# A change to a kernel

A Trainium2 kernel in Tile for eight cores. Each change is traced through the code before it is run; then its result is given, and at the end why.

## The inputs

From the reference program:

~~~python
kernel_name = 'mk_xattn_ffn_d1_seqx_r4_57e658'
~~~

The reference program's inputs, by name, type and shape, before any split over the cores:

~~~text
x: bfloat16 [4, 512, 256]
ctx_1024: bfloat16 [4, 1601, 256]
L0_xattn_Wq: bfloat16 [256, 256]
L0_xattn_bq: bfloat16 [256]
L0_xattn_Wk: bfloat16 [256, 256]
L0_xattn_bk: bfloat16 [256]
L0_xattn_Wv: bfloat16 [256, 256]
L0_xattn_bv: bfloat16 [256]
L0_xattn_Wo: bfloat16 [256, 256]
L0_xattn_bo: bfloat16 [256]
L0_ffn_gate_w: bfloat16 [8, 256]
L0_ffn_w_up: bfloat16 [8, 768, 256]
L0_ffn_w_down: bfloat16 [8, 256, 384]
L0_ffn_sg_gate: bfloat16 [384, 256]
L0_ffn_sg_up: bfloat16 [384, 256]
L0_ffn_sg_down: bfloat16 [256, 384]
~~~

## The kernel

This version passes the check below.

~~~python
from concourse import bass, mybir
from concourse.masks import make_identity
F32 = mybir.dt.float32
BF = mybir.dt.bfloat16
I32 = mybir.dt.int32
ACTF = mybir.ActivationFunctionType
ALU = mybir.AluOpType
def input_shard_spec():
    b = ("core_a", "core_b")
    return {"x": (b, None, None), "ctx_1024": (b, None, None)}
def kernel(tc, ins, outs):
    nc = tc.nc
    out = outs[0]
    x_d = ins["x"]
    ctx_d = ins["ctx_1024"]
    import contextlib
    with contextlib.ExitStack() as st:
        cst = st.enter_context(tc.sbuf_pool(name="cst", bufs=1))
        wk = st.enter_context(tc.sbuf_pool(name="wk", bufs=2))
        hp = st.enter_context(tc.sbuf_pool(name="hp", bufs=3))
        po = st.enter_context(tc.psum_pool(name="po", bufs=1))
        pa = contextlib.ExitStack()
        ps = pa.enter_context(tc.psum_pool(name="ps", bufs=3))
        ET = mybir.EngineType
        startup = contextlib.ExitStack()
        startup.enter_context(tc.manual_schedule(engines={ET.Pool, ET.PE, ET.DVE, ET.Activation}))
        warm = cst.tile([128, 512], BF, name="warm")
        nc.vector.memset(warm[:], 0.0)
        par_v = nc.vector.snap(nc.vector.partition_id() & 1)
        xa = cst.tile([128, 2, 2, 256], BF, name="xa")
        nc.sync.dma_start(out=xa[:], in_=x_d[0].rearrange("(t p two) d -> p t two d", t=2, p=128, two=2))
        ctxT = cst.tile([128, 2, 512], BF, name="ctxT")
        wnat = {}
        def load_w(n, eng):
            t = cst.tile([128, 2, 256], BF, name="nat" + n)
            eng.dma_start(out=t[:], in_=ins["L0_xattn_" + n].rearrange("(c p) d -> p c d", p=128))
            wnat[n] = t
        load_w("Wk", nc.sync)
        load_w("Wq", nc.sync)
        load_w("Wv", nc.sync)
        nc.sync.dma_start_transpose(out=ctxT[:], in_=ctx_d[0, 0:512, :])
        bqkv = cst.tile([128, 3, 2], BF, name="bqkv")
        bo_bc = cst.tile([128, 256], BF, name="bo_bc")
        gate_n = cst.tile([8, 256], BF, name="gate_n")
        WoT = cst.tile([128, 2, 256], BF, name="WoT")
        nc.sync.dma_start_transpose(out=WoT[:], in_=ins["L0_xattn_Wo"][:, :])
        nc.sync.dma_start(out=bo_bc[:], in_=ins["L0_xattn_bo"][None, :].to_broadcast([128, 256]))
        nc.sync.dma_start(out=gate_n[:], in_=ins["L0_ffn_gate_w"][:, :])
        def load_b(i, n):
            nc.gpsimd.dma_start(out=bqkv[:, i, :], in_=ins["L0_xattn_" + n].rearrange("(c p) -> p c", p=128))
        acw = cst.tile([128, 1], F32, name="acw")
        nc.vector.memset(acw[:], 0.0)
        nc.scalar.activation(out=acw[:], in_=acw[:], func=ACTF.Exp)
        hm = cst.tile([128, 8], F32, name="hm")
        nc.gpsimd.memset(hm[:], 1.0)
        nc.gpsimd.affine_select(out=hm[:], in_=hm[:], compare_op=ALU.is_ge, fill=0.0, base=0,
                                pattern=[[-16, 8]], channel_multiplier=1)
        nc.gpsimd.affine_select(out=hm[:], in_=hm[:], compare_op=ALU.is_ge, fill=0.0, base=15,
                                pattern=[[16, 8]], channel_multiplier=-1)
        hmB = cst.tile([128, 8, 128], BF, name="hmB")
        nc.vector.tensor_copy(out=hmB[:], in_=hm[:].unsqueeze(2).to_broadcast([128, 8, 128]))
        ident = cst.tile([128, 128], BF, name="ident")
        make_identity(nc, ident[:])
        mhalf = cst.tile([128, 2], F32, name="mhalf")
        nc.gpsimd.memset(mhalf[:], -0.5)
        load_b(0, "bk")
        load_b(1, "bq")
        M01 = cst.tile([128, 2, 64], BF, name="M01")
        nc.gpsimd.memset(M01[:], 1.0)
        nc.gpsimd.affine_select(out=M01[:], in_=M01[:], compare_op=ALU.is_ge, fill=0.0, base=0,
                                pattern=[[1, 2], [2, 64]], channel_multiplier=-1)
        PT = [cst.tile([128, 16, 256], BF, name="PT0"), cst.tile([128, 16, 512], BF, name="PT1")]
        V1 = cst.tile([128, 4, 16, 17], BF, name="V1")
        nc.vector.memset(V1[:, :, :, 16:17], 1.0)
        wg, wu, wd = [], [], []
        guT = cst.tile([128, 2, 384], BF, name="sgT")
        uuT = cst.tile([128, 2, 384], BF, name="suT")
        ddT = cst.tile([128, 3, 256], BF, name="sdT")
        nc.sync.dma_start_transpose(out=guT[:], in_=ins["L0_ffn_sg_gate"][:, :])
        nc.sync.dma_start_transpose(out=uuT[:], in_=ins["L0_ffn_sg_up"][:, :])
        nc.sync.dma_start_transpose(out=ddT[:], in_=ins["L0_ffn_sg_down"][:, :])
        wg.append(guT[:, :, :]); wu.append(uuT[:, :, :]); wd.append(ddT[:, :, :])
        upv = ins["L0_ffn_w_up"].rearrange("e r d -> (e r) d")
        dnv = ins["L0_ffn_w_down"].rearrange("e r d -> (e r) d")
        for e in range(0, 8, 2):
            upT = cst.tile([128, 2, 1536], BF, name=f"upT{e}")
            dnT = cst.tile([128, 3, 512], BF, name=f"dnT{e}")
            nc.sync.dma_start_transpose(out=upT[:], in_=upv[e * 768:(e + 2) * 768, :])
            nc.sync.dma_start_transpose(out=dnT[:], in_=dnv[e * 256:(e + 2) * 256, :])
            for k in range(2):
                wg.append(upT[:, :, k * 768:k * 768 + 384])
                wu.append(upT[:, :, k * 768 + 384:k * 768 + 768])
                wd.append(dnT[:, :, k * 256:(k + 1) * 256])
        def layernorm(src, dst, tag):
            mv = wk.tile([128, 2], F32, name="mv", tag="mv" + tag)
            st6 = wk.tile([128, 6], F32, name="st", tag="st" + tag)
            nc.vector.bn_stats(out=st6[:], in_=src)
            yield
            nc.vector.bn_aggr(out=mv[:], in_=st6[:])
            ve = wk.tile([128, 1], F32, name="ve", tag="ve" + tag)
            nc.vector.tensor_scalar(out=ve[:], in0=mv[:, 1:2], scalar1=1e-5, scalar2=None, op0=ALU.add)
            rstd = wk.tile([128, 1], F32, name="rstd", tag="rs" + tag)
            nc.gpsimd.tensor_tensor(out=rstd[:], in0=ve[:], in1=mhalf[:, 0:1], op=ALU.pow)
            yield
            nc.vector.tensor_scalar(out=dst, in0=src, scalar1=mv[:, 0:1], scalar2=rstd[:],
                                    op0=ALU.subtract, op1=ALU.mult)
            yield
        pw = ps.tile([128, 512], F32, name="pw", tag="s")
        def fill(n):
            for _ in range(n):
                nc.tensor.matmul(pw[:], warm[:, 0:128], warm[:], start=True, stop=True)
        WT = {"Wo": WoT}
        def wtrans(n, eng):
            p = ps.tile([128, 2, 256], BF, name="ptr", tag="s")
            for c in range(2):
                for o in range(2):
                    nc.tensor.transpose(p[:, c, o * 128:(o + 1) * 128], wnat[n][:, o, c * 128:(c + 1) * 128], ident[:])
            t = cst.tile([128, 2, 256], BF, name="T" + n)
            if eng is nc.scalar:
                nc.scalar.copy(out=t[:], in_=p[:])
            else:
                nc.vector.tensor_copy(out=t[:], in_=p[:])
            WT[n] = t
        KT = cst.tile([128, 2, 512], BF, name="KT")
        QTs = cst.tile([128, 2, 2, 128], BF, name="QTs")
        QTm = cst.tile([128, 2, 2, 8, 128], BF, name="QTm")
        b32 = cst.tile([128, 2, 2], F32, name="b32")
        def kproj(o):
            p = ps.tile([128, 512], F32, name="pk", tag="s")
            for c in range(2):
                nc.tensor.matmul(p[:], WT["Wk"][:, c, o * 128:(o + 1) * 128], ctxT[:, c, :], start=c == 0, stop=c == 1)
            nc.scalar.activation(out=KT[:, o, :], in_=p[:], func=ACTF.Identity, bias=b32[:, 0, o:o + 1])
        v_t = {}
        def vevac(kt2, eng):
            (eng.copy if eng is nc.scalar else eng.tensor_copy)(
                out=V1[:, 2 * kt2:2 * kt2 + 2, :, 0:16], in_=v_t[kt2][:].rearrange("p k (h d) -> p k h d", h=16))
        def vproj(kt2):
            p = (po if kt2 else ps).tile([128, 2, 256], F32, name="pv", tag="m" if kt2 else "s")
            for k in range(2):
                kt = kt2 * 2 + k
                for c in range(2):
                    nc.tensor.matmul(p[:, k, :], ctxT[:, c, kt * 128:(kt + 1) * 128], WT["Wv"][:, c, :], start=c == 0, stop=c == 1)
            v_t[kt2] = p
        xn = cst.tile([128, 2, 256], BF, name="xn")
        xnT = cst.tile([128, 2, 2, 128], BF, name="xnT")
        xsel = [xa[:, t, bass.ds(par_v, 1), :][:, 0, :] for t in range(2)]
        pq = [None, None]
        def xtrans(t):
            p = (po if t else ps).tile([128, 2, 128], BF, name="pxt", tag="m" if t else "s")
            for c in range(2):
                nc.tensor.transpose(p[:, c, :], xn[:, t, c * 128:(c + 1) * 128], ident[:])
            nc.vector.tensor_copy(out=xnT[:, t, :, :], in_=p[:])
        def qproj(t):
            pq[t] = (po if t else ps).tile([128, 2, 128], F32, name="pq", tag="m" if t else "s")
            for o in range(2):
                for c in range(2):
                    nc.tensor.matmul(pq[t][:, o, :], WT["Wq"][:, c, o * 128:(o + 1) * 128], xnT[:, t, c, :], start=c == 0, stop=c == 1)
        def qs(t, o):
            nc.vector.tensor_scalar(out=QTs[:, t, o, :], in0=pq[t][:, o, :], scalar1=b32[:, 1, o:o + 1], scalar2=0.25,
                                    op0=ALU.add, op1=ALU.mult)
        def qm(t, o, m0):
            nc.vector.tensor_tensor(out=QTm[:, t, o, m0:m0 + 4, :], in0=QTs[:, t, o, None, :].to_broadcast([128, 4, 128]),
                                    in1=hmB[:, m0:m0 + 4, :], op=ALU.mult)
        fill(4)
        pw = ps.tile([128, 512], F32, name="pw2", tag="s")
        fill(2)
        ln0 = layernorm(xsel[0], xn[:, 0, :], "a0")
        ln1 = layernorm(xsel[1], xn[:, 1, :], "a1")
        next(ln0)
        next(ln0)
        load_b(2, "bv")
        wtrans("Wk", nc.vector)
        wtrans("Wq", nc.scalar)
        next(ln0)
        next(ln1)
        wtrans("Wv", nc.scalar)
        xtrans(0)
        next(ln1)
        nc.vector.tensor_copy(out=b32[:], in_=bqkv[:, 0:2, :])
        kproj(0)
        qproj(0)
        qs(0, 0)
        qs(0, 1)
        qm(0, 0, 0)
        kproj(1)
        nc.gpsimd.memset(PT[0][:, :, 0:64], 0.0)
        par_p = nc.gpsimd.snap(nc.gpsimd.partition_id() & 1)
        bvT = cst.tile([128, 2, 128], BF, name="bvT")
        nc.gpsimd.tensor_copy(out=bvT[:], in_=bqkv[:, 2, :].unsqueeze(2).to_broadcast([128, 2, 128]))
        nc.gpsimd.memset(PT[1][:, :, 0:64], 0.0)
        xb = cst.tile([128, 2, 256], F32, name="xb")
        for t in range(2):
            nc.gpsimd.tensor_tensor(out=xb[:, t, :], in0=xa[:, t, bass.ds(par_p, 1), :][:, 0, :], in1=bo_bc[:], op=ALU.add)
        o_ps = [None, None]
        s_t = {}
        def korder(t):
            return [1, 0] if t == 0 else [3, 2, 0, 1]
        def heads(t, i):
            return slice(4 * i, 4 * i + 4) if t == 0 else slice(2 * i, 2 * i + 2)
        def scores(t, i):
            s = ps.tile([128, 2, 512], F32, name="s", tag="s")
            s_t[t, i] = s
            for n, kt in enumerate(korder(t)):
                lo = 64 if n == 0 else 0
                c0, c1 = max(0, 128 * n - 64), 128 * n + 64
                for g in range(2):
                    h = (4 * i + 2 * g) if t == 0 else 2 * i + g
                    c, m = h // 8, h % 8
                    lhs = KT[:, c, kt * 128:(kt + 1) * 128]
                    if t == 0:
                        nc.tensor.matmul(s[:, g, 0:384].rearrange("p (h q) -> p h q", h=2)[:, :, c0:c1], lhs,
                                         QTm[:, 0, c, m:m + 2, lo:128], start=True, stop=True)
                    else:
                        nc.tensor.matmul(s[:, g, c0:c1], lhs, QTm[:, 1, c, m, lo:128], start=True, stop=True)
        def soft(t, i):
            s = s_t.pop((t, i))
            P = PT[t][:, heads(t, i), :]
            if t == 0:
                nc.scalar.activation(out=P[:, :, 64:256].rearrange("p (g h) q -> p g h q", g=2),
                                     in_=s[:, :, 0:384].rearrange("p g (h q) -> p g h q", h=2), func=ACTF.Exp)
            else:
                nc.scalar.activation(out=P[:, :, 64:512], in_=s[:, :, 0:448], func=ACTF.Exp)
            D = P[:, :, 64:192].rearrange("p h (b q) -> p h b q", b=2)
            (nc.gpsimd if t else nc.vector).tensor_tensor(out=D, in0=D, in1=M[:, None, None, :].to_broadcast([128, 4 - 2 * t, 2, 64]),
                                                          op=ALU.mult)
        def pv(t, i):
            ko = korder(t)
            for h in range(16)[heads(t, i)]:
                for n, kt in enumerate(ko):
                    nc.tensor.matmul(o_ps[t][:, h, :], PT[t][:, h, 128 * n:128 * n + 128], V1[:, kt, h, :],
                                     start=n == 0, stop=n == len(ko) - 1)
        x1 = [None, None]
        xT = [None, None]
        xh = [None, None]
        xs = [None, None]
        gT = cst.tile([128, 2, 8], BF, name="gT")
        def gate_trans():
            p = po.tile([128, 2, 8], BF, name="pg", tag="m")
            for c in range(2):
                nc.tensor.transpose(p[:, c, :], gate_n[:, c * 128:(c + 1) * 128], ident[0:8, 0:8])
            nc.vector.tensor_scalar(out=gT[:], in0=p[:], scalar1=-1.0, scalar2=None, op0=ALU.mult)
        safe = cst.tile([128, 2], BF, name="safe")
        def post(t, On=None):
            if On is None:
                o = o_ps[t]
                r = wk.tile([128, 16], F32, name="r", tag=f"r{t}")
                nc.vector.reciprocal(out=r[:], in_=o[:, :, 16])
                yield "r"
                On = wk.tile([128, 16, 16], BF, name="On", tag=f"On{t}")
                nc.vector.tensor_tensor(out=On[:], in0=o[:, :, 0:16], in1=r[:].unsqueeze(2).to_broadcast([128, 16, 16]), op=ALU.mult)
                ge = wk.tile([128, 16], F32, name="ge", tag=f"ge{t}")
                nc.vector.tensor_scalar(out=ge[:], in0=r[:], scalar1=1e-25, scalar2=None, op0=ALU.is_ge)
                nc.vector.scalar_tensor_tensor(out=ge[:], in0=r[:], scalar=1e25, in1=ge[:], op0=ALU.is_le, op1=ALU.mult,
                                               accum_out=safe[:, t:t + 1])
                yield "On"
            p = po.tile([128, 2, 128], BF, name="pOT", tag="m")
            Of = On[:].rearrange("p h d -> p (h d)")
            for c in range(2):
                nc.tensor.transpose(p[:, c, :], Of[:, c * 128:(c + 1) * 128], ident[:])
            OT = wk.tile([128, 2, 128], BF, name="OT", tag=f"OT{t}")
            nc.vector.tensor_copy(out=OT[:], in_=p[:])
            yield "OT"
            p = po.tile([128, 256], F32, name="pwo", tag="m")
            for c in range(2):
                nc.tensor.matmul(p[:], bvT[:, c, :], WT["Wo"][:, c, :], start=c == 0, stop=False)
            for c in range(2):
                nc.tensor.matmul(p[:], OT[:, c, :], WT["Wo"][:, c, :], start=False, stop=c == 1)
            x1[t] = cst.tile([128, 256], F32, name=f"x1_{t}")
            nc.vector.tensor_tensor(out=x1[t][:], in0=p[:], in1=xb[:, t, :], op=ALU.add)
            yield "x1"
            x2 = cst.tile([128, 256], BF, name=f"x2_{t}")
            ln = layernorm(x1[t][:], x2[:], f"b{t}")
            next(ln)
            yield "bn"
            next(ln)
            yield "aggr"
            next(ln)
            yield "x2"
            p = po.tile([128, 2, 128], BF, name="px2", tag="m")
            for c in range(2):
                nc.tensor.transpose(p[:, c, :], x2[:, c * 128:(c + 1) * 128], ident[:])
            xT[t] = cst.tile([128, 2, 128], BF, name=f"xT{t}")
            xh[t] = cst.tile([128, 2, 128], BF, name=f"xh{t}")
            nc.vector.tensor_copy(out=xT[t][:], in_=p[:])
            yield "xT"
            nc.vector.tensor_scalar(out=xh[t][:], in0=xT[t][:], scalar1=0.5, scalar2=None, op0=ALU.mult)
            yield "xh"
            p = po.tile([128, 8], F32, name="plg", tag="m")
            for c in range(2):
                nc.tensor.matmul(p[:], xT[t][:, c, :], gT[:, c, :], start=c == 0, stop=c == 1)
            mx = wk.tile([128, 8], F32, name="mx", tag=f"mx{t}")
            nc.vector.max(out=mx[:], in_=p[:])
            ex = wk.tile([128, 8], F32, name="ex", tag=f"ex{t}")
            nc.scalar.activation(out=ex[:], in_=p[:], func=ACTF.Exp, bias=mx[:, 7:8], scale=-1.0)
            yield "max"
            em = wk.tile([128, 8], F32, name="em", tag=f"em{t}")
            sm = wk.tile([128, 1], F32, name="sm", tag=f"sm{t}")
            nc.vector.scalar_tensor_tensor(out=em[:], in0=p[:], scalar=mx[:, 6:7], in1=ex[:], op0=ALU.is_le, op1=ALU.mult,
                                           accum_out=sm[:])
            rs = wk.tile([128, 1], F32, name="rsm", tag=f"rsm{t}")
            nc.vector.reciprocal(out=rs[:], in_=sm[:])
            yield "em"
            comb = wk.tile([128, 8], F32, name="comb", tag=f"cb{t}")
            nc.vector.tensor_scalar(out=comb[:], in0=em[:], scalar1=rs[:], scalar2=0.5, op0=ALU.mult, op1=ALU.mult)
            yield "comb"
            D = wk.tile([128, 8, 128], BF, name="D", tag=f"D{t}")
            xs[t] = cst.tile([128, 2, 8, 128], BF, name=f"xs{t}")
            for q in range(2):
                for e in range(4 * q, 4 * q + 4):
                    nc.vector.tensor_scalar(out=D[:, e, :], in0=ident[:], scalar1=comb[:, e:e + 1], scalar2=None, op0=ALU.mult)
                yield "D"
                for c in range(2):
                    p = pf.tile([128, 512], F32, name="pxs", tag="gu")
                    nc.tensor.matmul(p[:], x2[:, c * 128:(c + 1) * 128],
                                     D[:, 4 * q:4 * q + 4, :].rearrange("p e q -> p (e q)"), start=True, stop=True)
                    ov = xs[t][:, c, 4 * q:4 * q + 4, :].rearrange("p e q -> p (e q)")
                    if c == 1 or t == 0:
                        nc.vector.tensor_copy(out=ov, in_=p[:])
                    else:
                        nc.scalar.copy(out=ov, in_=p[:])
                yield "xs"
        y_all = cst.tile([128, 2, 256], BF, name="y_all")
        y_ps = [None, None]
        h_t = {}
        g_t = {}
        def gu(t, e):
            ss = [pf.tile([128, 512], F32, name="ff", tag="gu") for b in range(2)]
            for b, (w, rhs) in enumerate(((wg[e], xT[t][:]), (wu[e], xh[t][:] if e == 0 else xs[t][:, :, e - 1, :]))):
                for h in range(3):
                    for c in range(2):
                        nc.tensor.matmul(ss[b][:, h * 128:(h + 1) * 128], w[:, c, h * 128:(h + 1) * 128], rhs[:, c, :],
                                         start=c == 0, stop=c == 1)
            th = hp.tile([128, 384], BF, name="th", tag="th")
            nc.scalar.activation(out=th[:], in_=ss[0][:, 0:384], func=ACTF.Tanh, scale=0.5)
            ub = hp.tile([128, 384], BF, name="ub", tag="ub")
            nc.scalar.copy(out=ub[:], in_=ss[1][:, 0:384])
            g_t[t, e] = ss[0], th, ub
        def glu1(t, e):
            g, th, ub = g_t.pop((t, e))
            a = hp.tile([128, 384], BF, name="a", tag="a")
            nc.vector.scalar_tensor_tensor(out=a[:], in0=th[:], scalar=1.0, in1=g[:, 0:384], op0=ALU.add, op1=ALU.mult)
            g_t[t, e] = a, ub
        def glu2(t, e):
            a, ub = g_t.pop((t, e))
            hh = hp.tile([128, 384], BF, name="hh", tag="hh")
            nc.vector.tensor_tensor(out=hh[:], in0=a[:], in1=ub[:], op=ALU.mult)
            h_t[t, e] = hh
        def down(t, e):
            if e == 0:
                y_ps[t] = po.tile([128, 256], F32, name="y", tag="oy")
            hh = h_t.pop((t, e))
            for h in range(3):
                nc.tensor.matmul(y_ps[t][:], hh[:, h * 128:(h + 1) * 128], wd[e][:, h, :],
                                 start=e == 0 and h == 0, stop=e == 8 and h == 2)
            if e == 8:
                nc.vector.tensor_tensor(out=y_all[:, t, :], in0=y_ps[t][:], in1=x1[t][:], op=ALU.add)
        ones = cst.tile([128, 2], BF, name="ones")
        nc.gpsimd.memset(ones[:], 1.0)
        def count_safe():
            p = po.tile([1, 2], F32, name="pcnt", tag="m")
            nc.tensor.matmul(p[:], ones[:, 0:1], safe[:], start=True, stop=True)
            n_safe = cst.tile([1, 1], I32, name="n_safe")
            with nc.allow_low_precision("counts"):
                nc.vector.reduce_sum(out=n_safe[:], in_=p[:], axis=mybir.AxisListType.X)
            return nc.values_load(n_safe[0:1, 0:1], engines=[ET.PE, ET.DVE, ET.Activation, ET.Pool], min_val=0, max_val=6000)
        def exact_attention(t):
            nk = 256 * (t + 1)
            am = cst.tile([128, 2, 512], F32, name="am")
            nc.gpsimd.memset(am[:], 0.0)
            nc.gpsimd.affine_select(out=am[:], in_=am[:], compare_op=ALU.is_ge, fill=-3e38, base=256 * t,
                                    pattern=[[1, 2], [-1, 512]], channel_multiplier=2)
            On = wk.tile([128, 16, 16], BF, name="On", tag=f"On{t}")
            for h in range(16):
                c, m = h // 8, h % 8
                p = pf.tile([128, 512], F32, name="es", tag="gu")
                nc.tensor.matmul(p[:, 0:nk], QTm[:, t, c, m, :], KT[:, c, 0:nk], start=True, stop=True)
                sm = wk.tile([128, 512], F32, name="sm_", tag="esm")
                nc.vector.tensor_tensor(out=sm[:, 0:nk], in0=p[:, 0:nk], in1=am[:, bass.ds(par_v, 1), 0:nk][:, 0, :], op=ALU.add)
                mx = wk.tile([128, 2], F32, name="emx", tag="emx")
                nc.vector.reduce_max(out=mx[:, 0:1], in_=sm[:, 0:nk], axis=mybir.AxisListType.X)
                nc.vector.tensor_scalar(out=mx[:, 1:2], in0=mx[:, 0:1], scalar1=-1.0, scalar2=None, op0=ALU.mult)
                P = wk.tile([128, 512], BF, name="eP", tag="eP")
                rs = wk.tile([128, 2], F32, name="ers", tag="ers")
                nc.scalar.activation(out=P[:, 0:nk], in_=sm[:, 0:nk], func=ACTF.Exp, bias=mx[:, 1:2], accum_out=rs[:, 0:1])
                p = pf.tile([128, 512], BF, name="ept", tag="gu")
                for kt in range(nk // 128):
                    nc.tensor.transpose(p[:, kt * 128:(kt + 1) * 128], P[:, kt * 128:(kt + 1) * 128], ident[:])
                eT = wk.tile([128, 512], BF, name="eT", tag="eT")
                nc.vector.tensor_copy(out=eT[:, 0:nk], in_=p[:, 0:nk])
                p = pf.tile([128, 16], F32, name="eo", tag="gu")
                for kt in range(nk // 128):
                    nc.tensor.matmul(p[:], eT[:, kt * 128:(kt + 1) * 128], V1[:, kt, h, 0:16], start=kt == 0, stop=kt == nk // 128 - 1)
                nc.vector.reciprocal(out=rs[:, 1:2], in_=rs[:, 0:1])
                nc.vector.tensor_scalar(out=On[:, h, :], in0=p[:], scalar1=rs[:, 1:2], scalar2=None, op0=ALU.mult)
            return On
        def step(g):
            if g is not None:
                next(g, None)
        steps = [(0, i) for i in range(4)] + [(1, i) for i in range(8)]
        N = len(steps)
        posts = [None, None]
        def upto(g, *names):
            for name in names:
                while next(g) != name:
                    pass
        def upto(g, *names):
            for name in names:
                while next(g) != name:
                    pass
        scores(0, 0)
        next(ln1)
        qm(0, 0, 4)
        scores(0, 1)
        vproj(0)
        qm(0, 1, 0)
        xtrans(1)
        scores(0, 2)
        M = cst.tile([128, 64], BF, name="M")
        nc.vector.tensor_copy(out=M[:], in_=M01[:, bass.ds(par_v, 1), :])
        units = [(t, e) for t in range(2) for e in range(9)]
        o_ps[0] = po.tile([128, 16, 17], F32, name="o0", tag="oy")
        for n, (t, i) in enumerate(steps):
            early, late = {4: (None, "On"), 5: ("OT", "x1"), 6: ("bn", "aggr"), 7: ("x2", "xT"), 8: ("xh", "max"),
                           9: ("comb", "D"), 10: ("xs", "D"), 11: ("xs", None)}.get(n, (None, None))
            if n < N - 3:
                soft(t, i)
            if n == 0:
                qm(0, 1, 4)
                qproj(1)
                vevac(0, nc.scalar)
                scores(*steps[3])
                qs(1, 0)
                qs(1, 1)
                qm(1, 0, 0)
            elif n + 3 < N:
                if early:
                    upto(posts[0], early)
                scores(*steps[n + 3])
            elif early:
                upto(posts[0], early)
            if n == 1:
                qm(1, 0, 4)
                vproj(1)
            if n == 2:
                gate_trans()
            if n == 4:
                vevac(1, nc.scalar)
            if n in (3, 4):
                qm(1, 1, 4 * (n - 3))
            if n == N - 4:
                for k in range(N - 3, N):
                    soft(*steps[k])
                pa.close()
                pf = st.enter_context(tc.psum_pool(name="pf", bufs=6, reuse_waits="tile"))
            if n == N - 3:
                gu(*units[0])
            k = n - 1 if n < 5 else n - 2
            if k >= 0 and n != 5:
                if steps[k] == (1, 0):
                    o_ps[1] = po.tile([128, 16, 17], F32, name="o1", tag="oy")
                pv(*steps[k])
            if n == 4:
                posts[0] = post(0)
            if late:
                upto(posts[0], late)
        glu1(*units[0])
        pv(*steps[N - 2])
        gu(*units[1])
        pv(*steps[N - 1])
        posts[1] = post(1)
        upto(posts[1], "On")
        glu1(*units[1])
        glu2(*units[0])
        plan = (("OT", "x1"), ("bn", "aggr"), ("x2", None), ("xT", "xh"), ("max", None), ("em", "comb"), ("D", None), ("xs", "D"), ("xs", None))
        U = len(units)
        for n in range(U):
            A, B = plan[n] if n < len(plan) else (None, None)
            if n + 2 < U:
                gu(*units[n + 2])
                glu1(*units[n + 2])
            if A:
                upto(posts[1], A)
            down(*units[n])
            if n + 1 < U:
                glu2(*units[n + 1])
            if B:
                upto(posts[1], B)
            if n == 12:
                n_ok = count_safe()
        with tc.If(n_ok < 5096, preferred_fallthrough_block=False):
            for t in range(2):
                for _ in post(t, exact_attention(t)):
                    pass
                for e in range(9):
                    gu(t, e)
                    glu1(t, e)
                    glu2(t, e)
                    down(t, e)
        st.enter_context(startup)
        every = cst.tile([128, 8, 512], BF, name="every")
        with tc.collective(replica_groups=[list(range(8))], shared_outs=[every[:]], sems=1) as cc:
            (recv,) = cc.sems
            inc = cc.remote_dma_broadcast_einops(every[:], y_all[:].rearrange("p t d -> p (t d)"), remote_sem=recv,
                                                 repeat="R p f -> S p R f")
            cc.wait_inc(recv, inc, acquire=[every[:]])
        for r in range(8):
            ov = out[r // 2].rearrange("(t p two) d -> two p t d", t=2, p=128, two=2)
            nc.sync.dma_start(out=ov[r % 2], in_=every[:, r, :].rearrange("p (t d) -> p t d", t=2))
~~~

## The check

Each version is built for the chip and then run in the instruction-level simulator with its race detector on. The run must end, and the outputs must be finite and agree with the reference within bounds. A version can fail by a data race, a semaphore race, a deadlock, NaN or inf, wrong values, a read of memory that it has not written, or a refusal by the build. The simulator fills memory that was never written with NaN and refuses most reads of bytes that still belong to an earlier tile. Tile gives a tile its slot at its first write; tiles of one tag take their slots in the order in which the code first writes them, while other ready work may be reordered; a deadlock over slots is found when the kernel is built.

## Change 1, to the kernel above

~~~diff
--- before.py
+++ after.py
@@ -229,10 +229,10 @@
                 for n, kt in enumerate(ko):
                     nc.tensor.matmul(o_ps[t][:, h, :], PT[t][:, h, 128 * n:128 * n + 128], V1[:, kt, h, :],
                                      start=n == 0, stop=n == len(ko) - 1)
-        x1 = [None, None]
-        xT = [None, None]
-        xh = [None, None]
-        xs = [None, None]
+        x1 = [cst.tile([128, 256], F32, name=f"x1_{t}") for t in range(2)]
+        xT = [cst.tile([128, 2, 128], BF, name=f"xT{t}") for t in range(2)]
+        xh = [cst.tile([128, 2, 128], BF, name=f"xh{t}") for t in range(2)]
+        xs = [cst.tile([128, 2, 8, 128], BF, name=f"xs{t}") for t in range(2)]
         gT = cst.tile([128, 2, 8], BF, name="gT")
         def gate_trans():
             p = po.tile([128, 2, 8], BF, name="pg", tag="m")
@@ -265,10 +265,9 @@
                 nc.tensor.matmul(p[:], bvT[:, c, :], WT["Wo"][:, c, :], start=c == 0, stop=False)
             for c in range(2):
                 nc.tensor.matmul(p[:], OT[:, c, :], WT["Wo"][:, c, :], start=False, stop=c == 1)
-            x1[t] = cst.tile([128, 256], F32, name=f"x1_{t}")
             nc.vector.tensor_tensor(out=x1[t][:], in0=p[:], in1=xb[:, t, :], op=ALU.add)
             yield "x1"
-            x2 = cst.tile([128, 256], BF, name=f"x2_{t}")
+            x2 = wk.tile([128, 256], BF, name="x2", tag=f"x2_{t}")
             ln = layernorm(x1[t][:], x2[:], f"b{t}")
             next(ln)
             yield "bn"
@@ -279,8 +278,6 @@
             p = po.tile([128, 2, 128], BF, name="px2", tag="m")
             for c in range(2):
                 nc.tensor.transpose(p[:, c, :], x2[:, c * 128:(c + 1) * 128], ident[:])
-            xT[t] = cst.tile([128, 2, 128], BF, name=f"xT{t}")
-            xh[t] = cst.tile([128, 2, 128], BF, name=f"xh{t}")
             nc.vector.tensor_copy(out=xT[t][:], in_=p[:])
             yield "xT"
             nc.vector.tensor_scalar(out=xh[t][:], in0=xT[t][:], scalar1=0.5, scalar2=None, op0=ALU.mult)
@@ -304,7 +301,6 @@
             nc.vector.tensor_scalar(out=comb[:], in0=em[:], scalar1=rs[:], scalar2=0.5, op0=ALU.mult, op1=ALU.mult)
             yield "comb"
             D = wk.tile([128, 8, 128], BF, name="D", tag=f"D{t}")
-            xs[t] = cst.tile([128, 2, 8, 128], BF, name=f"xs{t}")
             for q in range(2):
                 for e in range(4 * q, 4 * q + 4):
                     nc.vector.tensor_scalar(out=D[:, e, :], in0=ident[:], scalar1=comb[:, e:e + 1], scalar2=None, op0=ALU.mult)
@@ -319,7 +315,8 @@
                     else:
                         nc.scalar.copy(out=ov, in_=p[:])
                 yield "xs"
-        y_all = cst.tile([128, 2, 256], BF, name="y_all")
+        y_all = [cst.tile([128, 256], BF, name=f"y{t}") for t in range(2)]
+        every = [cst.tile([128, 8, 256], BF, name=f"every{t}") for t in range(2)]
         y_ps = [None, None]
         h_t = {}
         g_t = {}
@@ -353,7 +350,7 @@
                 nc.tensor.matmul(y_ps[t][:], hh[:, h * 128:(h + 1) * 128], wd[e][:, h, :],
                                  start=e == 0 and h == 0, stop=e == 8 and h == 2)
             if e == 8:
-                nc.vector.tensor_tensor(out=y_all[:, t, :], in0=y_ps[t][:], in1=x1[t][:], op=ALU.add)
+                nc.vector.tensor_tensor(out=y_all[t][:], in0=y_ps[t][:], in1=x1[t][:], op=ALU.add)
         ones = cst.tile([128, 2], BF, name="ones")
         nc.gpsimd.memset(ones[:], 1.0)
         def count_safe():
@@ -362,7 +359,7 @@
             n_safe = cst.tile([1, 1], I32, name="n_safe")
             with nc.allow_low_precision("counts"):
                 nc.vector.reduce_sum(out=n_safe[:], in_=p[:], axis=mybir.AxisListType.X)
-            return nc.values_load(n_safe[0:1, 0:1], engines=[ET.PE, ET.DVE, ET.Activation, ET.Pool], min_val=0, max_val=6000)
+            return n_safe
         def exact_attention(t):
             nk = 256 * (t + 1)
             am = cst.tile([128, 2, 512], F32, name="am")
@@ -393,6 +390,33 @@
                 nc.vector.reciprocal(out=rs[:, 1:2], in_=rs[:, 0:1])
                 nc.vector.tensor_scalar(out=On[:, h, :], in0=p[:], scalar1=rs[:, 1:2], scalar2=None, op0=ALU.mult)
             return On
+        def fallback(n_ok, flying):
+            with tc.If(n_ok < 5096, preferred_fallthrough_block=False):
+                for t in range(2):
+                    for _ in post(t, exact_attention(t)):
+                        pass
+                for e in range(9):
+                    gu(0, e)
+                    glu1(0, e)
+                    glu2(0, e)
+                    down(0, e)
+                for u in flying:
+                    gu(*u)
+                    glu1(*u)
+                    if len(flying[u]) == 1:
+                        glu2(*u)
+                        new = [h_t.pop(u)]
+                    else:
+                        new = g_t.pop(u)
+                    for o, n in zip(flying[u], new):
+                        nc.vector.tensor_copy(out=o[:], in_=n[:])
+        def send(t):
+            with tc.collective(replica_groups=[list(range(8))], shared_outs=[every[t][:]], sems=1) as cc:
+                (recv,) = cc.sems
+                inc = cc.remote_dma_broadcast_einops(every[t][:], y_all[t][:], remote_sem=recv, repeat="R p f -> S p R f")
+                cc.wait_inc(recv, inc, acquire=[every[t][:]])
+            nc.sync.dma_start(out=out[:, 256 * t:256 * t + 256, :].rearrange("b (p two) d -> p b (two d)", two=2),
+                              in_=every[t][:].rearrange("p (b two) d -> p b (two d)", two=2))
         def step(g):
             if g is not None:
                 next(g, None)
@@ -485,24 +509,17 @@
                 glu2(*units[n + 1])
             if B:
                 upto(posts[1], B)
-            if n == 12:
-                n_ok = count_safe()
-        with tc.If(n_ok < 5096, preferred_fallthrough_block=False):
-            for t in range(2):
-                for _ in post(t, exact_attention(t)):
-                    pass
-                for e in range(9):
-                    gu(t, e)
-                    glu1(t, e)
-                    glu2(t, e)
-                    down(t, e)
+            if n == 4:
+                n_safe = count_safe()
+            if n == 6:
+                n_ok = nc.values_load(n_safe[0:1, 0:1], engines=[ET.PE, ET.DVE, ET.Activation, ET.Pool], min_val=0, max_val=6000)
+            if n == 8:
+                flying = {u: [h_t[u]] for u in list(h_t)}
+                flying.update({u: list(g_t[u]) for u in list(g_t)})
+                saved = dict(h_t), dict(g_t)
+                fallback(n_ok, flying)
+                h_t.update(saved[0])
+                g_t.update(saved[1])
+                send(0)
         st.enter_context(startup)
-        every = cst.tile([128, 8, 512], BF, name="every")
-        with tc.collective(replica_groups=[list(range(8))], shared_outs=[every[:]], sems=1) as cc:
-            (recv,) = cc.sems
-            inc = cc.remote_dma_broadcast_einops(every[:], y_all[:].rearrange("p t d -> p (t d)"), remote_sem=recv,
-                                                 repeat="R p f -> S p R f")
-            cc.wait_inc(recv, inc, acquire=[every[:]])
-        for r in range(8):
-            ov = out[r // 2].rearrange("(t p two) d -> two p t d", t=2, p=128, two=2)
-            nc.sync.dma_start(out=ov[r % 2], in_=every[:, r, :].rearrange("p (t d) -> p t d", t=2))
+        send(1)
~~~

### Trace

1. The diff, hunk by hunk.
 - `x1`, `xT`, `xh`, `xs` become tiles of `cst`, made once per `t`; the assignments inside `post` go.
 - `x2` moves from `cst` to `wk` under tag `x2_{t}`, two slots.
 - `y_all` becomes two [128, 256] tiles, and `every` two [128, 8, 256] tiles made early.
 - `down` writes `y_all[t][:]`.
 - `count_safe` returns the tile `n_safe`; `values_load` moves to the loop.
 - New `fallback(n_ok, flying)` and `send(t)`.
 - In the last loop, `count_safe()` moves from n == 12 to n == 4, `values_load` goes to n == 6, and `fallback` and `send(0)` go to n == 8. The old `tc.If` and the single collective go; `send(1)` ends the kernel.

2. Persistent tiles. `x1[t]` is written in `post` by `out=x1[t][:], in0=p[:], in1=xb[:, t, :]` before the layernorm and before `down` at e == 8 reads it. `xT[t]` is written before `xh[t]`. For `xs[1]`, the first half (q = 0, e 0..3) is written at n = 7 ("xs"), and `gu(1,1)` at n = 8 reads index 0. The second half is written at n = 8, and index 4 is first read by `gu(1,5)` at n = 12. Every read follows its write in the code.

3. Space. `x2` grows from 2 × 512 bytes to 2 × 2 × 512. `every` was 8 × 512 × 2 = 8192 bytes and is now 2 × 4096; `y_all` keeps 1024 bytes in all. Growth is about 1 KiB per partition, so no further sum is needed.

4. State at n == 8. The loop has run `gu(1,1)`, `glu1(1,1)`, `down(0,8)` and `glu2(1,0)`. So `h_t` holds (1,0) with one `hh`, and `g_t` holds (1,1) with `(a, ub)`. `flying` is {(1,0): [hh], (1,1): [a, ub]}. In `fallback`, unit (1,0) takes the `len == 1` branch, pops its new `hh` and copies it into the old one; (1,1) pops `(a, ub)` and copies both. `h_t.update(saved[0])` and the line for `g_t` put the old handles back. The bookkeeping closes.

5. Do the live `hh`, `a` and `ub` starve the fallback? `hp` has three slots per tag. One slot of each of those tags is held across the `If`, leaving two, and each unit in the fallback uses one at a time and finishes it in `glu2` or `down`. The free slots suffice where slots come from a free pool.

6. `y_ps`. Tag "oy" has one slot. `y_ps[0]` is last read in `down(0,8)` at n = 8. The fallback takes a fresh one and reads it at e == 8. `y_ps[1]` is first written by `down(1,0)` at n = 9, after both. That closes.

7. `send`. `every[t][:, b*2:b*2+2, :]` viewed as `p (b two) d -> p b (two d)` goes to rows `256*t + 2*p + two` of batch `b`. The old code put rank r = 2b + two at `out[b]`, row `t*256 + 2p + two`. The addresses agree. `y_all[0]` is final after `fallback`, and its collective stands outside the `If`, so all cores send. The internal allocation of the semaphores of `tc.collective` is not printed.

8. `count_safe` at n == 4: are its data ready? `safe[:, 0:1]` comes from `post(0)` and `safe[:, 1:2]` from `post(1)` before its "On", reached by `upto(posts[1], "On")` ahead of the loop. `ones` is set by `nc.gpsimd.memset`. The data are ready.

9. `count_safe` at n == 4: is its PSUM slot free? It asks for `po.tile([1, 2], F32, name="pcnt", tag="m")`. Pool `po` has `bufs=1`, so tag "m" owns exactly one slot. Who held it before? `plan[4]` is `("max", None)`. Reaching "max" runs `p = po.tile([128, 8], F32, name="plg", tag="m")`, its two matmuls, `nc.vector.max(out=mx[:], in_=p[:])` and the Exp activation, then stops at `yield "max"`.

 Is `plg` finished there? After that yield comes `scalar_tensor_tensor(out=em[:], in0=p[:], scalar=mx[:, 6:7], ...)`, where `p` is still `plg`. That read belongs to "em", and `plan[5]` is `("em", "comb")`. It is therefore issued at n = 5, after `count_safe`. At the old place, n == 12, `posts[1]` had ended at n = 8 and the slot was free.

10. Does this only stall, or does it close a cycle? The engines:
 - PE: the matmul into `pcnt` waits for the release of `plg`, whose last reader is the `em` instruction.
 - DVE, in code order: `max` (n = 4), `reduce_sum(out=n_safe[:], in_=p[:])` reading `pcnt` (n = 4), then `glu1(1 unit of n = 5)`, then `em`.
 - `reduce_sum` waits for the `pcnt` matmul; the matmul waits for `em`; `em` stands behind `reduce_sum` on DVE.
 The cycle closes if DVE keeps code order.

11. Could `em` be moved ahead of `reduce_sum`? Its operands `mx`, `ex` and `plg` are ready, so a free scheduler could. But `startup.enter_context(tc.manual_schedule(engines={ET.Pool, ET.PE, ET.DVE, ET.Activation}))` names both PE and DVE. `startup` is only handed to `st` after the loop, so it is open at n = 4. By its name it leaves those four queues in the order written. The Trainium skill's PSUM page also says that VectorE's queue is strict FIFO, so nothing passes a waiting `reduce_sum` on the chip.

12. Does the passing code already take "m" this way without trouble? `vproj(1)` at n == 1 holds "m" until `vevac(1, nc.scalar)` at n == 4, while `gate_trans` asks for it at n == 2. There the last reader is on Activation. Before it stand only `soft` calls up to step 4, whose scores were issued on PE at n == 1, ahead of `gate_trans`. PE waits but Activation gets through. In the new case the reader that would free the slot sits on DVE behind the instruction that needs the new tile, so the resemblance does not rescue it.

13. Remaining places. `values_load` at n == 6 follows the write of `n_safe` and would be fine if reached. The copies `out=o[:], in_=n[:]` are SBUF to SBUF on DVE with equal shapes [128, 384] BF.

14. Weighing. The bookkeeping of the fallback and the output addresses hold. The one firm fault is `pcnt` taking the only "m" slot between the two DVE reads of `plg`. With DVE and PE in code order it is a cycle on every schedule, and a slot deadlock is found when the kernel is built, before any value or semaphore is examined. The remaining doubt is whether `manual_schedule` lets `em` move forward. The forecast is a deadlock.

Verdict before the run: it deadlocks (chance of passing: 9 in 100).

### Result

The version deadlocked.

~~~text
concourse.bass_interp.DeadlockException: Deadlock detected!
Tile pcnt_809 (needed by I-810, InstMatmult from kernel.py::358) is waiting for a slot of tag 'm' of pool 'po' (bufs=1); all of that tag's slots are held by plg_797.
If the tiles on a line above must be live at the same time, raise bufs= for their tag or give some of them another tag.
Core 0, ins I-812, InstTensorReduce from kernel.py::361 deadlocked waiting for instruction I-810, InstMatmult from kernel.py::358 to complete in instruction I-812
Core 0, ins I-815, InstMatmult from kernel.py::328 deadlocked waiting for instruction I-810, InstMatmult from kernel.py::358 to start in instruction I-815
Core 0, ins I-816, InstMatmult from kernel.py::328 deadlocked waiting for instruction I-815, InstMatmult from kernel.py::328 to start in instruction I-816
Core 0, ins I-817, InstMatmult from kernel.py::328 deadlocked waiting for instruction I-816, InstMatmult from kernel.py::328 to start in instruction I-817
Core 0, ins I-820, InstMatmult from kernel.py::328 deadlocked waiting for instruction I-818, InstMatmult from kernels/ti
~~~

## Trying a fix

Steps 9 to 11 already found this: `pcnt_809` (I-810) waits for the one "m" slot held by `plg_797`, and I-812 is the `reduce_sum` standing before `em` on DVE. `count_safe()` can follow `em`; n == 5 does and still precedes `values_load`.

~~~diff
--- before.py
+++ after.py
@@ -510,5 +510,5 @@
             if B:
                 upto(posts[1], B)
-            if n == 4:
+            if n == 5:
                 n_safe = count_safe()
             if n == 6:
~~~

At n == 5 `upto(posts[1], B)` has reached "comb", so the last read of `plg` stands before `reduce_sum` on DVE, and the single "m" slot comes free. `values_load` at n == 6 still follows the write of `n_safe`. No tile or byte is added. What remains is a fault the deadlock hid: the branch at n == 8 with `hh`, `a` and `ub` live across it, or two collectives in place of one. The printed bookkeeping holds, so passing is likely. Chance of passing: 83 in 100.

The patched version passed the check.

The run confirms that with `count_safe()` at n == 5 the version passes the check; the patched version was not run on a chip. The patch cures the fault. It gives up one of the two trips between the count and `values_load`. By the code, n == 3 would serve too and keep the distance longer: `px2` has been read by then and `plg` is not yet written. That place was not run.

## Why change 1 failed

The deciding rule is in the code: one slot per tag, and the holder's last reader must not stand, on an engine kept in code order, behind an instruction that needs the next tile of that tag. Before the change, n == 12 was safe, because `em`, the last read of `plg`, had been issued at n == 5 and `posts[1]` takes no later tile of "m".

On a chip. The build stops while the instructions are being ordered, so no program exists and nothing reaches a chip.

The trace in hindsight. Steps 9 to 11 decided it, and they hold. Step 5 is too broad in saying that each unit of the fallback finishes in `glu2` or `down`: the last tiles of the units in `flying` end in `tensor_copy`, which lets them be freed just as well. Step 11 rested on a reading of `manual_schedule` "By its name"; the result agrees with it, and so settles the doubt left in step 14 about `em` moving forward. Step 5's free slots in `hp` and step 7's unprinted semaphore allocation were left open; the patched version keeps both constructs and passes, so neither stops the check.

To carry over. When a block that takes a single-slot PSUM tag is moved to an earlier point among generators that yield in the middle of a tile's use, check where the current holder's last read stands. If it is already issued there, the slot comes free. If it comes later in the code, it must not stand, on an engine kept in code order, behind an instruction that waits for the new tile, directly or through another engine; `gate_trans` in step 12 is a case where a later read is harmless.
